# A change to a kernel

A Trainium2 kernel in raw Bass. Each change is traced through the code before it is run; then its result is given, and at the end why.

## The inputs

From the reference program:

~~~python
kernel_name = 'mk_macaron_d1_jaxref_r8_874bb7'
~~~

The reference program's inputs, by name, type and shape:

~~~text
L0_attn_x: float32 [4, 512, 128]
L0_attn_attn_W: float32 [128, 256]
L0_attn_attn_b: float32 [256]
L0_attn_freq_W: float32 [256, 64]
L0_attn_freq_b: float32 [64]
L0_attn_out_W: float32 [128, 128]
L0_attn_out_b: float32 [128]
L0_attn_proj_W: float32 [128, 128]
L0_attn_proj_b: float32 [128]
L0_attn_identity: float32 [128]
L0_ffn_norm_weight: float32 [128]
L0_ffn_router_w: float32 [8, 128]
L0_ffn_router_b: float32 [8]
L0_ffn_fc1_w: float32 [8, 512, 128]
L0_ffn_fc1_b: float32 [8, 512]
L0_ffn_fc2_w: float32 [8, 128, 512]
L0_ffn_fc2_b: float32 [8, 128]
~~~

## The kernel

This version passes the check below. Parts that the changes do not touch are left out, as marked.

~~~python
from contextlib import ExitStack
import numpy as np
import concourse.bass as bass
from concourse import mybir
BATCHES, SEQ, C = 4, 512, 128
P = 128
TOKENS = BATCHES * SEQ
TILES = TOKENS // P
TPB = SEQ // P
EXPERTS, FF = 8, 512
CAP = TOKENS // EXPERTS
FT = FF // P
CT = CAP // P
NF = 64
STEPS = (SEQ - 1).bit_length()
PAD = SEQ // 2
# ... lines 17 to 22 stand in the diff
SHIFTS = [26, 22, 18, 14, 10, 6, 2, 0]
SEGS = P // EXPERTS
# ... lines 25 to 28 left out
I32 = mybir.dt.int32
U32 = mybir.dt.uint32
# ... lines 31 to 37 stand in the diff
    f = np.zeros((P, CF_WIDTH), np.float32)
    at = {k: slice(o, o + w) for k, (o, w) in CF.items()}
# ... lines 40 to 42 left out
    f[:, at["below"]] = (e[:, None] == e[None]) & (g[:, None] < g[None])
    f[:, at["same"]] = e[:, None] == e[None]
# ... lines 45 to 54 stand in the diff
        i[:, DIGITS + d] = s
    i[:, DIGITS - 1] = np.where(g < 4, g, 0x40000000)
    return f, i
class Chain:
    def __init__(self, eng, sem):
        self.eng, self.sem, self.n, self.base = eng, sem, 0, 0
    def mark(self, ins):
        ins.then_inc(self.sem, 1)
        self.n += 1
    def wait(self):
        self.eng.wait_ge(self.sem, self.base + self.n)
    def link(self, ins):
        self.mark(ins)
        self.wait()
def build(nc, x, attn_w, attn_b, freq_w, freq_b, out_w, out_b, proj_w, proj_b, identity,
          norm_w, router_wt, router_b, blob, fc2_b, const_f, const_i, out):
    ctx = ExitStack()
    with ctx:
        def sb(name, shape, dt=F32):
            return ctx.enter_context(nc.sbuf_tensor(name, shape, dt))
        def sem(name):
            return ctx.enter_context(nc.semaphore(name))
        rows_dram = [nc.dram_tensor(f"rows{k}", [TOKENS, ROW], F32, kind="Internal").ap() for k in range(2)]
        acc_dram = [nc.dram_tensor(f"acc{k}", [TOKENS, C], F32, kind="Internal").ap() for k in range(2)]
        cf = sb("cf", [P, CF_WIDTH])
        ci = sb("ci", [P, 2 * DIGITS], I32)
        def const(name):
            o, w = CF[name]
            return cf[:, o:o + w]
        ident = const("ident")
        xres = sb("xres", [P, TILES, C])
        normed = sb("normed", [P, TILES, ROW])
        stats = sb("stats", [P, TILES, 6])
# ... lines 88 to 93 stand in the diff
        normed_t = sb("normed_t", [P, 2, SEQ])
        logits = sb("logits", [P, TILES, EXPERTS])
# ... lines 96 to 99 left out
        prob_et = sb("prob_et", [P, EXPERTS, TILES])
        prob_wide = sb("prob_wide", [P, TILES, EXPERTS, SEGS])
        prefix = sb("prefix", [P, 1], I32)
        cand = sb("cand", [P, 1], I32)
        digit = sb("digit", [P, 1], I32)
        passing = sb("passing", [P, 1])
        enough = sb("enough", [P, 1], BF16)
        compared = sb("compared", [P, TOKENS], BF16)
        prob_t = sb("prob_t", [P, P])
        above = sb("above", [P, P])
        equal = sb("equal", [P, P])
        equal_rank = sb("equal_rank", [P, P])
# ... lines 112 to 127 stand in the diff
        gate_sum = sb("gate_sum", [P, TILES])
        gate_cap = sb("gate_cap", [P, TILES])
# ... lines 130 to 141 stand in the diff
        attn_b_sb = sb("attn_b_sb", [P, 2])
        freq_in = sb("freq_in", [P, 2, NF])
        freq_sb = sb("freq_sb", [P, 2, 2, NF])
        out_w_sb = sb("out_w_sb", [P, C])
        proj_w_sb = sb("proj_w_sb", [P, C])
        ident_col = sb("ident_col", [P, 1])
        rows3 = sb("rows3", [3, 3, C])
        rest3 = sb("rest3", [3, 2, 3 * C])
        parts3 = sb("parts3", [3, 3, 3 * C], BF16)
        pick3 = sb("pick3", [3, 2, 3 * C])
        bias3 = sb("bias3", [3, 3, C], BF16)
# ... lines 153 to 160 left out
        z_rec = sb("z_rec", [P, 2, TPB])
        gated = sb("gated", [P, 2, SEQ])
# ... lines 163 to 184 stand in the diff
        a_qv = sem("a_qv")
        a_f = sem("a_f")
        a_turns = sem("a_turns")
        a_frac = sem("a_frac")
        a_waves = sem("a_waves")
# ... lines 190 to 194 left out
        a_proj = sem("a_proj")
        a_res = sem("a_res")
        block = ctx.enter_context(nc.Block())
        x_tiles = x.rearrange("b (t p) c -> p (b t) c", p=P)
        out_tiles = out.rearrange("b (t p) c -> p (b t) c", p=P)
# ... lines 200 to 206 stand in the diff
            sp.dma_start(router_sb[:, :], router_wt).then_inc(s_const, 16)
            sp.dma_start(router_bias[:, :], router_b.rearrange("(a e) -> a e", a=1).to_broadcast([P, EXPERTS]))\
              .then_inc(s_const, 16)
            sp.dma_start(attn_w_sb[:, :], attn_w).then_inc(s_wts, 16)
            sp.dma_start(attn_b_sb[:, :], attn_b).then_inc(s_wts, 16)
# ... lines 212 to 221 left out
            def load_expert(f, e, par):
                sp.dma_start(weights[:, par, :], blob_e[bass.ds(e, 1), :, :].rearrange("a p n -> (a p) n"))\
                  .then_inc(f[f"weights{par}"], 16)
                sp.dma_start(fc2_bias[:, par, :], fc2_b[bass.ds(e, 1), :].to_broadcast([P, C]))\
                  .then_inc(f[f"weights{par}"], 16)
            for k in range(2):
                f = ffn[k]
                if k:
                    sp.wait_ge(ffn[0]["y"], EXPERTS)
                for par in range(2):
# ... lines 232 to 265 stand in the diff
                for c in range(CT):
# ... lines 267 to 293 stand in the diff
                    act.wait_ge(f["norm_ps"], b + 1)
                    if b >= 2:
# ... lines 296 to 301 stand in the diff
                for b in range(BATCHES):
                    tiles = slice(b * TPB, (b + 1) * TPB)
                    nc.scalar.activation(
                        prob_wide[:, tiles, :, :],
                        normed[:, tiles, C:ROW].rearrange("p t (e a) -> p t e a", a=1)
# ... lines 307 to 328 stand in the diff
                nc.scalar.activation(v[:, b, :], bank[3][:, :], ACT.Identity,
                                     bias=attn_b_sb[:, 1:2]).then_inc(a_qv, 1)
            def copy_q(b, u):
                act.wait_ge(a_qt, u + 1)
                nc.scalar.activation(q[:, b, PAD:PAD + SEQ], bank[b % 2][:, :], ACT.Copy).then_inc(a_q, 1)
# ... lines 334 to 357 left out
            ffn_act(1)
        @block.vector
# ... lines 360 to 396 stand in the diff
                    router_bias[:, :].rearrange("p (a e) -> p a e", a=1).to_broadcast([P, TILES, EXPERTS]), ALU.add))
                link(nc.vector.tensor_reduce(tok_max[:, :], logits[:, :, :], X, ALU.max))
                nc.vector.tensor_tensor(logits[:, :, :], logits[:, :, :], over_tiles(tok_max[:, :]),
                                        ALU.subtract).then_inc(f["centred"], 1)
# ... lines 401 to 403 left out
                nc.vector.tensor_tensor(normed[:, :, C:ROW], expd[:, :, :], over_tiles(tok_rec[:, :]),
                                        ALU.mult).then_inc(f["prob"], 1)
                nc.vector.tensor_tensor(
                    prob_et[:, :, :], expd[:, :, :].rearrange("p t e -> p e t"),
                    tok_rec[:, :].rearrange("p (a t) -> p a t", a=1).to_broadcast([P, EXPERTS, TILES]),
# ... lines 409 to 429 stand in the diff
                                                   accum_out=tile_cnt[:, 0:1]))
                nc.vector.tensor_scalar(equal[:, :], prob_t[:, :], thr, None, ALU.is_equal, ALU.add,
                                        accum_out=tile_cnt[:, 1:2]).then_inc(f["cnt"], 1)
                dve.wait_ge(f["cnt"], 1)
# ... lines 434 to 440 left out
                nc.vector.scalar_tensor_tensor(picked[:, :], picked_eq[:, :], 1.0, above[:, :], ALU.mult, ALU.add,
                                               accum_out=tile_cnt[:, 2:3]).then_inc(f["pcnt"], 1)
                dve.wait_ge(f["pcnt"], 1)
# ... lines 444 to 539 stand in the diff
                    dve.wait_ge(a_waves, u - 1)
                nc.vector.scalar_tensor_tensor(frac[:, b % 2, :], turns[:, b % 2, :], -ROUND, quad[:, b % 2, :],
                                               ALU.add, ALU.subtract).then_inc(a_frac, 1)
# ... lines 543 to 564 left out
                    unit_norm((b - 1) % BATCHES, u - 1)
            assert chain.n == n0 + per
# ... lines 567 to 585 stand in the diff
                for t in range(TPB):
                    ins = nc.tensor.transpose(bank[b % 2][:, t * P:(t + 1) * P], normed[:, b * TPB + t, 0:C], ident)
                ins.then_inc(ready, 1)
            def ffn_pe(k):
                f = ffn[k]
                def logit_tiles(b):
                    pe.wait_ge(f["norm_t"], b + 1)
                    for t in range(TPB):
                        g = b * TPB + t
                        ins = nc.tensor.matmul(bank[2][:, g * EXPERTS:(g + 1) * EXPERTS],
                                               normed_t[:, b % 2, t * P:(t + 1) * P], router_sb[:, :],
                                               start=True, stop=True)
# ... lines 598 to 603 stand in the diff
                logit_tiles(BATCHES - 1)
                pe.wait_ge(f["prob_et"], 1)
                nc.tensor.transpose(bank[0][:, 0:P], prob_et[:, :, :].rearrange("p e t -> p (e t)"), ident)\
                    .then_inc(f["prob_ps"], 1)
                for b in range(BATCHES):
                    pe.wait_ge(f["wide"], b + 1)
                    for t in range(TPB):
# ... lines 611 to 617 stand in the diff
                pe.wait_ge(f["cnt"], 1)
                nc.tensor.matmul(bank[1][:, 8:9], const("same"), tile_cnt[:, 0:1], start=True, stop=True)
                nc.tensor.matmul(bank[1][:, 9:10], const("below"), tile_cnt[:, 1:2], start=True, stop=True)\
                    .then_inc(f["cnt_ps"], 1)
                pe.wait_ge(f["pcnt"], 1)
                nc.tensor.matmul(bank[1][:, 16:17], const("below"), tile_cnt[:, 2:3], start=True, stop=True)\
                    .then_inc(f["pcnt_ps"], 1)
# ... lines 625 to 685 stand in the diff
                    pe.wait_ge(a_qv, b)
                for h in range(2):
                    ins = nc.tensor.matmul(bank[2 + h][:, :], attn_w_sb[:, h * C:(h + 1) * C], normed_t[:, b % 2, :],
# ... lines 689 to 717 left out
            def back(b, u, first=False):
                pe.wait_ge(a_qtok, u + 1)
                if not first:
                    pe.wait_ge(a_q, u - 1)
# ... lines 722 to 728 stand in the diff
                    scanned(u - 1, u - 1, first=u < 3)
# ... lines 730 to 762 left out
        fc1_b.reshape(EXPERTS, FT, P).transpose(0, 2, 1)], axis=2).reshape(EXPERTS * P, BLOB)
# ... lines 764 to 777 left out
~~~

## The check

Each version is built for the chip and then run in the instruction-level simulator with its race detector on. The run must end, and the outputs must be finite and agree with the reference within bounds. A version can fail by a data race, a semaphore race, a deadlock, NaN or inf, wrong values, a read of memory that it has not written, or a refusal by the build. The simulator fills memory that was never written with NaN and refuses most reads of bytes that still belong to an earlier tile.

## Change 1, to the kernel above

~~~diff
--- before.py
+++ after.py
@@ -17,6 +17,7 @@
 ROW = C + EXPERTS
 BLOB = FF + FT * C + FT
 LN_EPS, RMS_EPS, MM_EPS, GATE_EPS = 1e-5, 1e-5, 1e-6, 1e-9
+PER_TURN = float(1.0 / (2.0 * np.pi))
 ROUND = 1.5 * 2.0**23
 TWO_PI = 6.283185
 DIGITS = 8
@@ -31,7 +32,7 @@
 X = mybir.AxisListType.X
 CF = {}
 for _name, _width in (("ident", P), ("below", P), ("same", P), ("tile_of", TILES), ("slot", CAP), ("part", CT),
-                      ("parity", 2), ("third", 3), ("quarter", P), ("base", 1)):
+                      ("half", CT), ("parity", 2), ("third", 3), ("quarter", P), ("base", 2)):
     CF[_name] = (sum(w for _, w in CF.values()), _width)
 CF_WIDTH = sum(w for _, w in CF.values())
 def constant_tables():
@@ -45,10 +46,11 @@
     f[:, at["tile_of"]] = g[:, None] == np.arange(TILES)[None]
     f[:, at["slot"]] = np.arange(CAP)[None]
     f[:, at["part"]] = p[:, None] + P * np.arange(CT)[None]
+    f[:, at["half"]] = f[:, at["part"]] + 0.5
     f[:, at["parity"]] = (e % 2)[:, None] == np.arange(2)[None]
     f[:, at["third"]] = p[:, None] == np.arange(3)[None]
     f[:, at["quarter"]] = (np.arange(P) >= NF)[None] * 0.25
-    f[:, at["base"]] = (g * P)[:, None]
+    f[:, at["base"]] = (g * P)[:, None] * f[:, at["parity"]]
     i = np.zeros((P, 2 * DIGITS), np.int32)
     for d, s in enumerate(SHIFTS):
         i[:, d] = g << s
@@ -88,6 +90,7 @@
         mv = sb("mv", [P, TILES, 2])
         newton = sb("newton", [P, 3, TILES])
         newton_b = sb("newton_b", [P, TILES])
+        shift_by = sb("shift_by", [P, TILES])
         norm_col = sb("norm_col", [P, 1])
         router_sb = sb("router_sb", [P, EXPERTS])
         router_bias = sb("router_bias", [P, EXPERTS])
@@ -112,16 +115,16 @@
         picked_eq = sb("picked_eq", [P, P])
         picked = sb("picked", [P, P])
         rank = sb("rank", [P, P])
-        ranks_bf = sb("ranks_bf", [P, P], BF16)
+        ranks_bf = sb("ranks_bf", [P, 2, P], BF16)
         tile_cnt = sb("tile_cnt", [P, 3])
         allowed = sb("allowed", [P, 1])
         picked_end = sb("picked_end", [P, 1])
-        first_slot = sb("first_slot", [P, 1])
-        own = sb("own", [P, 2, CAP])
-        owner = sb("owner", [P, 2, CAP], BF16)
+        own = sb("own", [P, CAP])
+        owner = sb("owner", [P, CAP], BF16)
         gates_t = sb("gates_t", [P, P])
         same_bf = sb("same_bf", [P, P], BF16)
-        before = sb("before", [P, EXPERTS * CT, P], BF16)
+        before = sb("before", [P, P], BF16)
+        before_act = sb("before_act", [P, P])
         token_in = sb("token_in", [P, EXPERTS * CT])
         token_f = sb("token_f", [P, EXPERTS * CT])
         token_i = sb("token_i", [P, EXPERTS * CT], I32)
@@ -130,12 +133,11 @@
         gate_rec = sb("gate_rec", [P, TILES])
         weights = sb("weights", [P, 2, BLOB])
         fc2_bias = sb("fc2_bias", [P, 2, C])
-        taken = sb("taken", [P, 2, CT, ROW])
-        slot_gate = sb("slot_gate", [P, EXPERTS, CT])
+        taken = sb("taken", [P, EXPERTS, CT, ROW])
         taken_t = sb("taken_t", [P, 2, CAP])
         hidden = sb("hidden", [P, 2, FT, CAP])
         y_sum = sb("y_sum", [P, 2, CT, C])
-        y_gated = sb("y_gated", [P, 2, CT, C])
+        y_gated = sb("y_gated", [P, 4, CT, C])
         acc_sb = sb("acc_sb", [P, TILES, C])
         zeros = sb("zeros", [P, TPB * C])
         attn_w_sb = sb("attn_w_sb", [P, 2 * C])
@@ -163,22 +165,27 @@
         quad = ctx.enter_context(nc.psum_tensor("quad", [P, 4, SEQ], F32))
         bank = [ctx.enter_context(nc.psum_tensor(f"bank{i}", [P, SEQ], F32)) for i in range(4)]
         s_const = sem("s_const")
-        s_x = sem("s_x")
+        s_x = [sem(f"s_x{b}") for b in range(BATCHES)]
         s_wts = sem("s_wts")
         s_zeros = sem("s_zeros")
         s_setup = sem("s_setup")
+        s_attn_setup = sem("s_attn_setup")
         s_out = sem("s_out")
         s_dve = sem("s_dve")
         ffn = []
         for k in range(2):
             f = {}
-            for n in ("normed", "norm_ps", "norm_t", "logit", "centred", "exp", "prob", "cand_ps", "prob_t",
-                      "enough", "digit_ps", "cnt", "cnt_ps", "pcnt", "pcnt_ps", "owner", "rank_ps", "token",
-                      "gates", "gsum_ps", "gsum", "rows", "take_ps", "take_t", "hid_ps", "hid", "y_ps", "y", "acc",
-                      "back", "done", "prob_et", "prob_ps", "wide", "weights0", "weights1", "taken0", "taken1", "ranked"):
+            for n in ("normed", "normed_act", "shift", "norm_ps", "norm_t", "logit", "centred", "exp", "prob",
+                      "prob_et", "prob_ps", "prob_t", "wide", "cand_ps", "enough", "digit_ps", "cnt", "cnt_ps",
+                      "pcnt", "pcnt_ps", "owner", "rank_ps", "token_act", "token", "gates", "gsum_ps", "rows",
+                      "take_ps", "take_t", "hid_ps", "hid", "y_ps", "y", "acc", "res",
+                      "weights0", "weights1", *(f"taken{e}" for e in range(EXPERTS)),
+                      *(f"back{b}" for b in range(BATCHES))):
                 f[n] = sem(f"s{k}_{n}")
             ffn.append(f)
+        a_shift = sem("a_shift")
         a_normed = sem("a_normed")
+        a_normed_act = sem("a_normed_act")
         a_norm_ps = sem("a_norm_ps")
         a_norm_t = sem("a_norm_t")
         a_qv_ps = sem("a_qv_ps")
@@ -200,7 +207,9 @@
         blob_e = blob.rearrange("(e p) n -> e p n", p=P)
         @block.sync
         def _(sp):
-            sp.dma_start(xres[:, :, :], x_tiles).then_inc(s_x, 16)
+            for b in range(BATCHES):
+                tiles = slice(b * TPB, (b + 1) * TPB)
+                sp.dma_start(xres[:, tiles, :], x_tiles[:, tiles, :]).then_inc(s_x[b], 16)
             sp.dma_start(cf[:, :], const_f).then_inc(s_const, 16)
             sp.dma_start(ci[:, :], const_i).then_inc(s_const, 16)
             sp.dma_start(norm_col[:, :], norm_w.rearrange("(p a) -> p a", a=1)).then_inc(s_const, 16)
@@ -232,34 +241,39 @@
                     load_expert(f, par, par)
                 sp.wait_ge(f["prob"], 1)
                 sp.dma_start(rows_dram[k].rearrange("(t p) n -> p t n", p=P), normed[:, :, :]).then_inc(f["rows"], 16)
-                with sp.Fori(1, EXPERTS // 2) as i:
-                    for par in range(2):
-                        sp.wait_ge(f["y"], i * 2 + (par - 1))
-                        load_expert(f, i * 2 + par, par)
+                for e in range(2, EXPERTS):
+                    sp.wait_ge(f["y"], e - 1)
+                    load_expert(f, e, e % 2)
                 sp.wait_ge(f["acc"], 16 * BATCHES + 32 * EXPERTS)
                 for b in range(BATCHES):
-                    sp.dma_start(acc_sb[:, b * TPB:(b + 1) * TPB, :],
-                                 acc_dram[k].rearrange("(t p) c -> p t c", p=P)[:, b * TPB:(b + 1) * TPB, :])\
-                      .then_inc(f["back"], 16)
-            sp.wait_ge(ffn[1]["done"], 1)
-            sp.dma_start(out_tiles, xres[:, :, :]).then_inc(s_out, 16)
-            sp.wait_ge(s_out, 16)
+                    tiles = slice(b * TPB, (b + 1) * TPB)
+                    sp.dma_start(acc_sb[:, tiles, :], acc_dram[k].rearrange("(t p) c -> p t c", p=P)[:, tiles, :])\
+                      .then_inc(f[f"back{b}"], 16)
+            for b in range(BATCHES):
+                tiles = slice(b * TPB, (b + 1) * TPB)
+                sp.wait_ge(ffn[1]["res"], b + 1)
+                sp.dma_start(out_tiles[:, tiles, :], xres[:, tiles, :]).then_inc(s_out, 16)
+            sp.wait_ge(s_out, 16 * BATCHES)
         @block.gpsimd
         def _(pool):
             nc.gpsimd.memset(zeros[:, :], 0.0).then_inc(s_zeros, 1)
             nc.gpsimd.memset(ones3[:, :], 1.0).then_inc(s_setup, 1)
+            pool.wait_ge(s_wts, 16 * 10)
+            nc.gpsimd.tensor_copy(q[:, :, 0:PAD], ident_col[:, :].rearrange("p (a b) -> p a b", a=1)
+                                  .to_broadcast([P, BATCHES, PAD])).then_inc(s_attn_setup, 1)
             pool.wait_ge(s_zeros, 1)
             for k in range(2):
                 for b in range(BATCHES):
                     pool.dma_start(acc_dram[k].rearrange("(p t) c -> p (t c)", p=P)[:, b * TPB * C:(b + 1) * TPB * C],
                                    zeros[:, :]).then_inc(ffn[k]["acc"], 16)
             def gather(f, k, e):
+                pool.wait_ge(f["token"], e // 2 + 1)
                 for c in range(CT):
                     n = e * CT + c
                     nc.gpsimd.indirect_dma_start(
-                        out=taken[:, e % 2, c, :], out_offset=None, in_=rows_dram[k],
+                        out=taken[:, e, c, :], out_offset=None, in_=rows_dram[k],
                         in_offset=bass.IndirectOffsetOnAxis(ap=token_i[:, n:n + 1], axis=0))\
-                      .then_inc(f[f"taken{e % 2}"], 16)
+                      .then_inc(f[f"taken{e}"], 16)
             def scatter(f, k, e):
                 pool.wait_ge(f["acc"], 16 * BATCHES + 32 * e)
                 pool.wait_ge(f["y"], e + 1)
@@ -267,27 +281,30 @@
                     n = e * CT + c
                     nc.gpsimd.indirect_dma_start(
                         out=acc_dram[k], out_offset=bass.IndirectOffsetOnAxis(ap=token_i[:, n:n + 1], axis=0),
-                        in_=y_gated[:, e % 2, c, :], in_offset=None, compute_op=ALU.add).then_inc(f["acc"], 16)
+                        in_=y_gated[:, e % 4, c, :], in_offset=None, compute_op=ALU.add).then_inc(f["acc"], 16)
             for k in range(2):
                 f = ffn[k]
-                pool.wait_ge(f["token"], 1)
                 pool.wait_ge(f["rows"], 16)
-                gather(f, k, 0)
-                gather(f, k, 1)
+                ahead = 4
+                for e in range(ahead):
+                    gather(f, k, e)
                 for e in range(EXPERTS):
-                    if e + 2 < EXPERTS:
-                        pool.wait_ge(f["take_t"], e + 1)
-                        gather(f, k, e + 2)
                     scatter(f, k, e)
-                if k:
-                    break
-                pool.wait_ge(s_wts, 16 * 10)
-                nc.gpsimd.tensor_copy(q[:, :, 0:PAD], ident_col[:, :].rearrange("p (a b) -> p a b", a=1)
-                                      .to_broadcast([P, BATCHES, PAD])).then_inc(s_setup, 1)
+                    if e + ahead < EXPERTS:
+                        gather(f, k, e + ahead)
         @block.scalar
         def _(act):
+            def normalise_odd(b, ready):
+                for g in range(b * TPB + 1, (b + 1) * TPB, 2):
+                    ins = nc.scalar.activation(normed[:, g, 0:C], xres[:, g, :], ACT.Identity,
+                                               bias=shift_by[:, g:g + 1], scale=newton[:, 1, g:g + 1])
+                ins.then_inc(ready, 1)
             def ffn_act(k):
                 f = ffn[k]
+                nc.scalar.preload_act_table(ACT.Exp)
+                act.wait_ge(f["shift"], 1)
+                normalise_odd(0, f["normed_act"])
+                normalise_odd(1, f["normed_act"])
                 if k == 0:
                     act.wait_ge(s_const, 16 * 5)
                 for b in range(BATCHES):
@@ -296,6 +313,8 @@
                         act.wait_ge(f["logit"], b - 1)
                     nc.scalar.activation(normed_t[:, b % 2, :], bank[b % 2][:, :], ACT.Copy, scale=norm_col[:, 0:1])\
                       .then_inc(f["norm_t"], 1)
+                    if b < 2:
+                        normalise_odd(b + 2, f["normed_act"])
                 act.wait_ge(f["centred"], 1)
                 nc.scalar.activation(expd[:, :, :], logits[:, :, :], ACT.Exp).then_inc(f["exp"], 1)
                 act.wait_ge(f["prob"], 1)
@@ -307,22 +326,33 @@
                         .to_broadcast([P, TPB, EXPERTS, SEGS]), ACT.Copy).then_inc(f["wide"], 1)
                 act.wait_ge(f["prob_ps"], 1)
                 nc.scalar.activation(prob_t[:, :], bank[0][:, 0:P], ACT.Copy).then_inc(f["prob_t"], 1)
-                with act.Fori(0, EXPERTS // 2) as i:
-                    for par in range(2):
-                        for half in range(2):
-                            act.wait_ge(f["hid_ps"], i * 4 + (2 * par + half + 1))
-                            for t in range(2):
-                                ft = 2 * half + t
-                                ins = nc.scalar.activation(
-                                    hidden[:, par, ft, :], quad[:, 2 * par + half, t * CAP:(t + 1) * CAP], ACT.Gelu,
-                                    bias=weights[:, par, FF + FT * C + ft:FF + FT * C + ft + 1])
-                            ins.then_inc(f["hid"], 1)
+                for n in range(4):
+                    act.wait_ge(f["rank_ps"], n + 1)
+                    ins = nc.scalar.activation(before_act[:, 0:P - 1], quad[:, n, 3 * P:4 * P - 1], ACT.Sign,
+                                               bias=const("half")[:, 1:2], scale=-1.0,
+                                               accum_out=token_in[:, 4 * n + 3:4 * n + 4])
+                    ins.then_inc(f["token_act"], 1)
+                for e in range(EXPERTS):
+                    for half in range(2):
+                        act.wait_ge(f["hid_ps"], 2 * e + half + 1)
+                        for t in range(2):
+                            ft = 2 * half + t
+                            ins = nc.scalar.activation(
+                                hidden[:, e % 2, ft, :], quad[:, 2 * (e % 2) + half, t * CAP:(t + 1) * CAP], ACT.Gelu,
+                                bias=weights[:, e % 2, FF + FT * C + ft:FF + FT * C + ft + 1])
+                        ins.then_inc(f["hid"], 1)
             ffn_act(0)
+            nc.scalar.preload_act_table(ACT.Sin)
+            act.wait_ge(a_shift, 1)
+            normalise_odd(0, a_normed_act)
+            normalise_odd(1, a_normed_act)
             for b in range(BATCHES):
                 act.wait_ge(a_norm_ps, b + 1)
                 if b >= 2:
                     act.wait_ge(a_qv_ps, b - 1)
                 nc.scalar.activation(normed_t[:, b % 2, :], bank[b % 2][:, :], ACT.Copy).then_inc(a_norm_t, 1)
+                if b < 2:
+                    normalise_odd(b + 2, a_normed_act)
                 act.wait_ge(a_qv_ps, b + 1)
                 nc.scalar.activation(q[:, b, PAD:PAD + SEQ], bank[2][:, :], ACT.Identity,
                                      bias=attn_b_sb[:, 0:1])
@@ -360,37 +390,36 @@
         def _(dve):
             chain = Chain(dve, s_dve)
             link = chain.link
-            def token_stats(tiles):
-                for g in tiles:
-                    link(nc.vector.bn_stats(stats[:, g, :], xres[:, g, :]))
-                for g in tiles:
-                    ins = nc.vector.bn_aggr(mv[:, g, :], stats[:, g, :])
-                    chain.mark(ins)
+            def token_stats(b):
+                for g in range(b * TPB, (b + 1) * TPB):
+                    chain.mark(nc.vector.bn_stats(stats[:, g, :], xres[:, g, :]))
                 chain.wait()
-            def inverse_root(mul, add):
+                for g in range(b * TPB, (b + 1) * TPB):
+                    chain.mark(nc.vector.bn_aggr(mv[:, g, :], stats[:, g, :]))
+            def inverse_root(mul, add, ready):
                 val, y, y2 = newton[:, 0, :], newton[:, 1, :], newton[:, 2, :]
                 link(nc.vector.tensor_scalar(val, mv[:, :, 1], mul, add, ALU.mult, ALU.add))
                 link(nc.vector.tensor_scalar(y.bitcast(I32), val.bitcast(I32), -0.5, 1597463007.0,
                                              ALU.mult, ALU.add))
-                for _ in range(4):
+                for _ in range(3):
                     link(nc.vector.tensor_tensor(y2, y, y, ALU.mult))
                     link(nc.vector.scalar_tensor_tensor(newton_b[:, :], y2, -0.5, val, ALU.mult, ALU.mult))
                     link(nc.vector.scalar_tensor_tensor(y, newton_b[:, :], 1.5, y, ALU.add, ALU.mult))
-            def normalise(ready, per):
-                for g in range(TILES):
-                    ins = nc.vector.tensor_scalar(normed[:, g, 0:C], xres[:, g, :], mv[:, g, 0:1],
-                                                  newton[:, 1, g:g + 1], ALU.subtract, ALU.mult)
-                    if g % per == per - 1:
-                        ins.then_inc(ready, 1)
+                nc.vector.scalar_tensor_tensor(shift_by[:, :], mv[:, :, 0], -1.0, y, ALU.mult, ALU.mult)\
+                    .then_inc(ready, 1)
+            def normalise_even(ready):
+                for b in range(BATCHES):
+                    for g in range(b * TPB, (b + 1) * TPB, 2):
+                        ins = nc.vector.tensor_scalar(normed[:, g, 0:C], xres[:, g, :], mv[:, g, 0:1],
+                                                      newton[:, 1, g:g + 1], ALU.subtract, ALU.mult)
+                    ins.then_inc(ready, 1)
             def over_tiles(a):
                 return a.rearrange("p (t a) -> p t a", a=1).to_broadcast([P, TILES, EXPERTS])
             def ffn_dve(k):
                 f = ffn[k]
-                token_stats(range(TILES))
-                inverse_root(1.0 + RMS_EPS, LN_EPS * RMS_EPS)
-                normalise(f["normed"], TPB)
-                if k == 0:
-                    dve.wait_ge(s_const, 16 * 5)
+                chain.wait()
+                inverse_root(1.0 + RMS_EPS, LN_EPS * RMS_EPS, f["shift"])
+                normalise_even(f["normed"])
                 dve.wait_ge(f["logit"], BATCHES)
                 link(nc.vector.tensor_tensor(
                     logits[:, :, :], bank[2][:, 0:P].rearrange("p (t e) -> p t e", e=EXPERTS),
@@ -409,21 +438,24 @@
                     ALU.mult).then_inc(f["prob_et"], 1)
                 link(nc.vector.memset(prefix[:, :], 0))
                 dve.wait_ge(f["cand_ps"], 1)
-                n0, per = chain.n, 4
-                with dve.Fori(0, DIGITS) as d:
-                    chain.base = d * per
-                    link(nc.vector.tensor_tensor(cand[:, :], prefix[:, :], ci[:, bass.ds(d, 1)], ALU.bitwise_or))
+                link(nc.vector.tensor_tensor(cand[:, :], prefix[:, :], ci[:, 0:1], ALU.bitwise_or))
+                for d in range(DIGITS):
                     link(nc.vector.tensor_scalar(compared[:, :], quad[:, :, :].rearrange("p a b -> p (a b)"),
                                                  cand[:, :].bitcast(F32), None, ALU.is_ge, ALU.add,
                                                  accum_out=passing[:, :]))
                     nc.vector.tensor_scalar(enough[:, :], passing[:, :], float(CAP), None, ALU.is_ge)\
                         .then_inc(f["enough"], 1)
+                    last = d == DIGITS - 1
+                    if not last:
+                        link(nc.vector.tensor_tensor(cand[:, :], prefix[:, :], ci[:, d + 1:d + 2], ALU.bitwise_or))
                     dve.wait_ge(f["digit_ps"], d + 1)
                     link(nc.vector.tensor_scalar(digit[:, :], bank[1][:, 0:1], -1.0, None, ALU.add))
-                    link(nc.vector.scalar_tensor_tensor(prefix[:, :], digit[:, :], ci[:, bass.ds(d + DIGITS, 1)],
-                                                        prefix[:, :], ALU.logical_shift_left, ALU.bitwise_or))
-                assert chain.n == n0 + per, chain.n - n0
-                chain.base, chain.n = 0, n0 + per * DIGITS
+                    shift = ci[:, DIGITS + d:DIGITS + d + 1]
+                    if not last:
+                        chain.mark(nc.vector.scalar_tensor_tensor(cand[:, :], digit[:, :], shift, cand[:, :],
+                                                                  ALU.logical_shift_left, ALU.bitwise_or))
+                    link(nc.vector.scalar_tensor_tensor(prefix[:, :], digit[:, :], shift, prefix[:, :],
+                                                        ALU.logical_shift_left, ALU.bitwise_or))
                 thr = prefix[:, :].bitcast(F32)
                 dve.wait_ge(f["prob_t"], 1)
                 chain.mark(nc.vector.tensor_scalar(above[:, :], prob_t[:, :], thr, None, ALU.is_gt, ALU.add,
@@ -444,96 +476,99 @@
                 nc.vector.tensor_tensor(gates_t[:, :], prob_t[:, :], picked[:, :], ALU.mult).then_inc(f["gates"], 1)
                 link(nc.vector.tensor_tensor_scan(rank[:, :], picked[:, :], picked[:, :], 0.0, ALU.add, ALU.bypass))
                 dve.wait_ge(f["pcnt_ps"], 1)
-                link(nc.vector.tensor_copy(first_slot[:, :], bank[1][:, 16:17]))
-                link(nc.vector.tensor_tensor(picked_end[:, :], first_slot[:, :], tile_cnt[:, 2:3], ALU.add))
-                link(nc.vector.tensor_scalar(ranks_bf[:, 0:P - 1], rank[:, 0:P - 1], first_slot[:, :], None, ALU.add))
-                link(nc.vector.tensor_copy(ranks_bf[:, P - 1:P], const("base")))
+                first_slot = bank[1][:, 16:17]
                 for par in range(2):
-                    link(nc.vector.tensor_scalar(own[:, par, :], const("slot"), picked_end[:, :],
-                                                 const("parity")[:, par:par + 1], ALU.is_lt, ALU.mult))
-                    nc.vector.scalar_tensor_tensor(owner[:, par, :], const("slot"), first_slot[:, :], own[:, par, :],
-                                                   ALU.is_ge, ALU.mult).then_inc(f["owner"], 1)
+                    nc.vector.tensor_scalar(ranks_bf[:, par, 0:P - 1], rank[:, 0:P - 1], first_slot,
+                                            const("parity")[:, par:par + 1], ALU.add, ALU.mult)
+                link(nc.vector.tensor_tensor(picked_end[:, :], first_slot, tile_cnt[:, 2:3], ALU.add))
+                link(nc.vector.tensor_scalar(own[:, :], const("slot"), picked_end[:, :], None, ALU.is_lt))
+                nc.vector.scalar_tensor_tensor(owner[:, :], const("slot"), first_slot, own[:, :],
+                                               ALU.is_ge, ALU.mult).then_inc(f["owner"], 1)
                 for n in range(4):
+                    cols = slice(4 * n, 4 * n + 4)
                     dve.wait_ge(f["rank_ps"], n + 1)
-                    ranks = quad[:, n, :].rearrange("p (a b t) -> p a b t", a=2, b=CT)
-                    chain.mark(nc.vector.tensor_copy(token_f[:, 4 * n:4 * n + 4].rearrange("p (a b) -> p a b", a=2),
-                                                     ranks[:, :, :, P - 1]))
-                    for c in range(CT):
-                        dst = before[:, 4 * n:4 * n + 4, 0:P - 1].rearrange("p (a b) t -> p a b t", b=CT)[:, :, c, :]
-                        chain.mark(nc.vector.tensor_scalar(dst, ranks[:, :, c, 0:P - 1], const("part")[:, c:c + 1],
-                                                           None, ALU.is_le))
-                chain.wait()
-                link(nc.vector.tensor_reduce(token_in[:, :], before[:, :, 0:P - 1], X, ALU.add))
-                nc.vector.tensor_tensor(token_i[:, :], token_f[:, :], token_in[:, :], ALU.add).then_inc(f["token"], 1)
+                    ranks = quad[:, n, :].rearrange("p (m t) -> p m t", t=P)
+                    chain.mark(nc.vector.tensor_copy(token_f[:, cols], ranks[:, :, P - 1]))
+                    for m in range(3):
+                        chain.mark(nc.vector.tensor_scalar(
+                            before[:, 0:P - 1], ranks[:, m, 0:P - 1], const("part")[:, m % CT:m % CT + 1], None,
+                            ALU.is_le, ALU.add, accum_out=token_in[:, 4 * n + m:4 * n + m + 1]))
+                    dve.wait_ge(f["token_act"], n + 1)
+                    last_in = token_in[:, 4 * n + 3:4 * n + 4]
+                    link(nc.vector.tensor_scalar(last_in, last_in, 0.5, (P - 1) / 2, ALU.mult, ALU.add))
+                    nc.vector.tensor_tensor(token_i[:, cols], token_f[:, cols], token_in[:, cols],
+                                            ALU.add).then_inc(f["token"], 1)
                 dve.wait_ge(f["gsum_ps"], 1)
                 link(nc.vector.tensor_scalar(gate_cap[:, :], bank[3][:, 0:TILES], GATE_EPS, None, ALU.max))
                 link(nc.vector.reciprocal(gate_rec[:, :], gate_cap[:, :]))
                 link(nc.vector.tensor_scalar(gate_sum[:, :], gate_rec[:, :], 0.5, None, ALU.mult))
-                def evacuate(e, par):
+                def evacuate(e):
                     dve.wait_ge(f["take_ps"], e + 1)
-                    nc.vector.tensor_scalar(taken_t[:, par, :], bank[par][:, 0:CAP], norm_col[:, 0:1], None,
-                                            ALU.mult)
-                    nc.vector.tensor_copy(slot_gate[:, bass.ds(e, 1), :].rearrange("p a c -> p (a c)"),
-                                          taken[:, par, :, bass.ds(e + C, 1)].rearrange("p c a -> p (c a)"))\
-                        .then_inc(f["take_t"], 1)
-                def output(e, par, i):
+                    nc.vector.tensor_scalar(taken_t[:, e % 2, :], bank[e % 2][:, 0:CAP], norm_col[:, 0:1], None,
+                                            ALU.mult).then_inc(f["take_t"], 1)
+                def output(e):
                     dve.wait_ge(f["y_ps"], e + 1)
-                    dve.wait_ge(f["acc"], e * 32 + (16 * BATCHES - 32))
+                    if e >= 4:
+                        dve.wait_ge(f["acc"], 16 * BATCHES + 32 * (e - 3))
                     link(nc.vector.tensor_tensor(
-                        y_sum[:, par, :, :], bank[2 + par][:, 0:CAP].rearrange("p (a c) -> p a c", a=CT),
-                        fc2_bias[:, par, :].rearrange("p (a c) -> p a c", a=1).to_broadcast([P, CT, C]), ALU.add))
+                        y_sum[:, e % 2, :, :], bank[2 + e % 2][:, 0:CAP].rearrange("p (a c) -> p a c", a=CT),
+                        fc2_bias[:, e % 2, :].rearrange("p (a c) -> p a c", a=1).to_broadcast([P, CT, C]), ALU.add))
                     for c in range(CT):
-                        ins = nc.vector.tensor_scalar(y_gated[:, par, c, :], y_sum[:, par, c, :],
-                                                      slot_gate[:, bass.ds(e, 1), c], None, ALU.mult)
+                        ins = nc.vector.tensor_scalar(y_gated[:, e % 4, c, :], y_sum[:, e % 2, c, :],
+                                                      taken[:, e, c, C + e:C + e + 1], None, ALU.mult)
                     ins.then_inc(f["y"], 1)
-                evacuate(0, 0)
-                evacuate(1, 1)
-                n0, per = chain.n, 2
-                with dve.Fori(0, EXPERTS // 2 - 1) as i:
-                    chain.base = i * per
-                    for par in range(2):
-                        evacuate(i * 2 + (par + 2), par)
-                        output(i * 2 + par, par, i)
-                chain.base, chain.n = 0, n0 + per * (EXPERTS // 2 - 1)
-                for par in range(2):
-                    output(EXPERTS - 2 + par, par, 0)
-                for b in range(BATCHES):
-                    dve.wait_ge(f["back"], 16 * BATCHES)
-                    for g in range(b * TPB, (b + 1) * TPB):
-                        ins = nc.vector.scalar_tensor_tensor(xres[:, g, :], acc_sb[:, g, :], gate_sum[:, g:g + 1],
-                                                             xres[:, g, :], ALU.mult, ALU.add)
+                if k == 0:
+                    attention_setup()
+                evacuate(0)
+                for e in range(1, EXPERTS):
+                    evacuate(e)
+                    if e >= 2:
+                        output(e - 2)
+                output(EXPERTS - 2)
+                output(EXPERTS - 1)
+            def residual(k, b):
+                f = ffn[k]
+                dve.wait_ge(f[f"back{b}"], 16)
+                for g in range(b * TPB, (b + 1) * TPB):
+                    ins = nc.vector.scalar_tensor_tensor(xres[:, g, :], acc_sb[:, g, :], gate_sum[:, g:g + 1],
+                                                         xres[:, g, :], ALU.mult, ALU.add)
+                    if g < (b + 1) * TPB - 1:
                         chain.mark(ins)
-                chain.wait()
-            dve.wait_ge(s_wts, 16 * 10)
-            link(nc.vector.tensor_scalar(
-                freq_sb[:, :, :, :].rearrange("p h d n -> p (h d) n"),
-                freq_in[:, :, :].rearrange("p h (d n) -> p h d n", d=1).to_broadcast([P, 2, 2, NF]),
-                float(1.0 / (2.0 * np.pi)), None, ALU.mult)) if False else None
-            for h in range(2):
-                for d in range(2):
-                    nc.vector.tensor_scalar(freq_sb[:, h, d, :], freq_in[:, h, :], float(1.0 / (2.0 * np.pi)), None,
-                                            ALU.mult)
+                ins.then_inc(f["res"], 1)
+                dve.wait_ge(f["res"], b + 1)
+            def attention_setup():
+                dve.wait_ge(s_wts, 16 * 10)
+                for h in range(2):
+                    for d in range(2):
+                        nc.vector.tensor_scalar(freq_sb[:, h, d, :], freq_in[:, h, :], PER_TURN, None, ALU.mult)
+                link(nc.vector.tensor_scalar(rows3[:, 0, :], rows3[:, 0, :], PER_TURN, None, ALU.mult))
+                link(nc.vector.tensor_tensor(rows3[:, 0, :], rows3[:, 0, :], const("quarter")[0:3, :], ALU.add))
+                rows_flat = rows3[:, :, :].rearrange("p a c -> p (a c)")
+                link(nc.vector.tensor_copy(parts3[:, 0, :], rows_flat))
+                link(nc.vector.tensor_tensor(rest3[:, 0, :], rows_flat, parts3[:, 0, :], ALU.subtract))
+                link(nc.vector.tensor_copy(parts3[:, 1, :], rest3[:, 0, :]))
+                link(nc.vector.tensor_tensor(rest3[:, 1, :], rest3[:, 0, :], parts3[:, 1, :], ALU.subtract))
+                link(nc.vector.tensor_copy(parts3[:, 2, :], rest3[:, 1, :]))
+                third = const("third")
+                link(nc.vector.tensor_scalar(pick3[:, 0, :], parts3[:, 0, :], third[0:3, 0:1], None, ALU.mult))
+                link(nc.vector.scalar_tensor_tensor(pick3[:, 1, :], parts3[:, 1, :], third[0:3, 1:2], pick3[:, 0, :],
+                                                    ALU.mult, ALU.add))
+                nc.vector.scalar_tensor_tensor(bias3[:, :, :].rearrange("p a c -> p (a c)"), parts3[:, 2, :],
+                                               third[0:3, 2:3], pick3[:, 1, :], ALU.mult, ALU.add)\
+                    .then_inc(s_attn_setup, 1)
+            for b in range(BATCHES):
+                dve.wait_ge(s_x[b], 16)
+                token_stats(b)
             dve.wait_ge(s_const, 16 * 5)
-            link(nc.vector.tensor_scalar(rows3[:, 0, :], rows3[:, 0, :], float(1.0 / (2.0 * np.pi)), None, ALU.mult))
-            link(nc.vector.tensor_tensor(rows3[:, 0, :], rows3[:, 0, :], const("quarter")[0:3, :], ALU.add))
-            rows_flat = rows3[:, :, :].rearrange("p a c -> p (a c)")
-            link(nc.vector.tensor_copy(parts3[:, 0, :], rows_flat))
-            link(nc.vector.tensor_tensor(rest3[:, 0, :], rows_flat, parts3[:, 0, :], ALU.subtract))
-            link(nc.vector.tensor_copy(parts3[:, 1, :], rest3[:, 0, :]))
-            link(nc.vector.tensor_tensor(rest3[:, 1, :], rest3[:, 0, :], parts3[:, 1, :], ALU.subtract))
-            link(nc.vector.tensor_copy(parts3[:, 2, :], rest3[:, 1, :]))
-            third = const("third")
-            link(nc.vector.tensor_scalar(pick3[:, 0, :], parts3[:, 0, :], third[0:3, 0:1], None, ALU.mult))
-            link(nc.vector.scalar_tensor_tensor(pick3[:, 1, :], parts3[:, 1, :], third[0:3, 1:2], pick3[:, 0, :],
-                                                ALU.mult, ALU.add))
-            link(nc.vector.scalar_tensor_tensor(bias3[:, :, :].rearrange("p a c -> p (a c)"), parts3[:, 2, :],
-                                                third[0:3, 2:3], pick3[:, 1, :], ALU.mult, ALU.add))
+            nc.vector.tensor_copy(ranks_bf[:, :, P - 1], const("base"))
             nc.vector.tensor_copy(same_bf[:, :], const("same")).then_inc(s_setup, 1)
-            dve.wait_ge(s_x, 16)
             ffn_dve(0)
-            token_stats(range(TILES))
-            inverse_root(1.0, LN_EPS)
-            normalise(a_normed, TPB)
+            for b in range(BATCHES):
+                residual(0, b)
+                token_stats(b)
+            chain.wait()
+            inverse_root(1.0, LN_EPS, a_shift)
+            normalise_even(a_normed)
             def fractions(b, u, first=False):
                 dve.wait_ge(a_turns, u + 1)
                 if not first:
@@ -567,19 +602,24 @@
             chain.base, chain.n = 0, n0 + per * (STEPS - 1)
             units = STEPS * BATCHES
             unit_norm(3, units - 1)
+            def add_projected(b):
+                dve.wait_ge(a_proj, b + 1)
+                link(nc.vector.tensor_tensor(
+                    xres[:, b * TPB:(b + 1) * TPB, :], bank[2 + b % 2][:, :].rearrange("p (t c) -> p t c", c=C),
+                    xres[:, b * TPB:(b + 1) * TPB, :], ALU.add))
+                token_stats(b)
             for b in range(BATCHES):
                 dve.wait_ge(a_q, units - BATCHES + b + 1)
                 if b >= 2:
                     dve.wait_ge(a_proj, b - 1)
                 nc.vector.tensor_tensor(gated[:, b % 2, :], q[:, b, PAD:PAD + SEQ], v[:, b, :],
                                         ALU.mult).then_inc(a_gated, 1)
-                dve.wait_ge(a_proj, b + 1)
-                chain.mark(nc.vector.tensor_tensor(
-                    xres[:, b * TPB:(b + 1) * TPB, :], bank[2 + b % 2][:, :].rearrange("p (t c) -> p t c", c=C),
-                    xres[:, b * TPB:(b + 1) * TPB, :], ALU.add))
-            chain.wait()
+                if b >= 1:
+                    add_projected(b - 1)
+            add_projected(BATCHES - 1)
             ffn_dve(1)
-            nc.vector.engine_nop().then_inc(ffn[1]["done"], 1)
+            for b in range(BATCHES):
+                residual(1, b)
         @block.tensor
         def _(pe):
             def transposes(b, ready, ps_free=None):
@@ -598,6 +638,7 @@
                     ins.then_inc(f["logit"], 1)
                 for b in range(BATCHES):
                     pe.wait_ge(f["normed"], b + 1)
+                    pe.wait_ge(f["normed_act"], b + 1)
                     transposes(b, f["norm_ps"])
                     if b >= 1:
                         logit_tiles(b - 1)
@@ -611,7 +652,7 @@
                         ins = nc.tensor.transpose(quad[:, b, t * P:(t + 1) * P],
                                                   prob_wide[:, b * TPB + t, :, :].rearrange("p e j -> p (e j)"), ident)
                 ins.then_inc(f["cand_ps"], 1)
-                with pe.Fori(0, DIGITS) as d:
+                for d in range(DIGITS):
                     pe.wait_ge(f["enough"], d + 1)
                     nc.tensor.matmul(bank[1][:, 0:1], same_bf[:, :], enough[:, :], start=True, stop=True)\
                         .then_inc(f["digit_ps"], 1)
@@ -625,61 +666,55 @@
                 pe.wait_ge(f["gates"], 1)
                 nc.tensor.matmul(bank[3][:, 0:TILES], gates_t[:, :], const("tile_of"), start=True, stop=True)\
                     .then_inc(f["gsum_ps"], 1)
-                pe.wait_ge(f["owner"], 2)
+                pe.wait_ge(f["owner"], 1)
                 for e in range(EXPERTS):
                     quarter = slice(32 * (e // 2), 32 * (e // 2) + 32)
                     for c in range(CT):
                         n = e * CT + c
                         ins = nc.tensor.matmul(quad[:, n // 4, (n % 4) * P:(n % 4 + 1) * P],
-                                               owner[quarter, e % 2, c * P:(c + 1) * P], ranks_bf[quarter, :],
+                                               owner[quarter, c * P:(c + 1) * P], ranks_bf[quarter, e % 2, :],
                                                start=True, stop=True)
                     if e % 2:
                         ins.then_inc(f["rank_ps"], 1)
-                def take(par, arrived):
-                    pe.wait_ge(f[f"taken{par}"], arrived)
+                def take(e):
+                    pe.wait_ge(f[f"taken{e}"], 32)
                     for c in range(CT):
-                        ins = nc.tensor.transpose(bank[par][:, c * P:(c + 1) * P], taken[:, par, c, 0:C], ident)
+                        ins = nc.tensor.transpose(bank[e % 2][:, c * P:(c + 1) * P], taken[:, e, c, 0:C], ident)
                     ins.then_inc(f["take_ps"], 1)
-                def fc1(e, par, arrived):
+                def fc1(e):
                     pe.wait_ge(f["take_t"], e + 1)
-                    pe.wait_ge(f[f"weights{par}"], arrived)
+                    pe.wait_ge(f[f"weights{e % 2}"], 32 * (e // 2 + 1))
                     for ft in range(FT):
-                        ins = nc.tensor.matmul(quad[:, 2 * par + ft // 2, (ft % 2) * CAP:(ft % 2 + 1) * CAP],
-                                               weights[:, par, ft * P:(ft + 1) * P], taken_t[:, par, :],
+                        ins = nc.tensor.matmul(quad[:, 2 * (e % 2) + ft // 2, (ft % 2) * CAP:(ft % 2 + 1) * CAP],
+                                               weights[:, e % 2, ft * P:(ft + 1) * P], taken_t[:, e % 2, :],
                                                start=True, stop=True)
                         if ft % 2:
                             ins.then_inc(f["hid_ps"], 1)
-                def fc2(e, par):
+                def fc2(e):
                     for c in range(CT):
                         for ft in range(FT):
                             if c == 0 and ft % 2 == 0:
-                                pe.wait_ge(f["hid"], e * 2 + (ft // 2 + 1))
-                            ins = nc.tensor.matmul(bank[2 + par][:, c * P:(c + 1) * P],
-                                                   hidden[:, par, ft, c * P:(c + 1) * P],
-                                                   weights[:, par, FF + ft * C:FF + (ft + 1) * C],
+                                pe.wait_ge(f["hid"], 2 * e + ft // 2 + 1)
+                            ins = nc.tensor.matmul(bank[2 + e % 2][:, c * P:(c + 1) * P],
+                                                   hidden[:, e % 2, ft, c * P:(c + 1) * P],
+                                                   weights[:, e % 2, FF + ft * C:FF + (ft + 1) * C],
                                                    start=ft == 0, stop=ft == FT - 1)
                     ins.then_inc(f["y_ps"], 1)
-                pe.wait_ge(f["token"], 1)
-                take(0, 32)
-                fc1(0, 0, 32)
-                take(1, 32)
-                pe.wait_ge(f["gsum_ps"], 1)
-                with pe.Fori(0, EXPERTS // 2 - 1) as i:
-                    fc1(i * 2 + 1, 1, i * 32 + 32)
-                    take(0, i * 32 + 64)
-                    fc2(i * 2, 0)
-                    fc1(i * 2 + 2, 0, i * 32 + 64)
-                    take(1, i * 32 + 64)
-                    fc2(i * 2 + 1, 1)
-                last = EXPERTS // 2
-                fc1(EXPERTS - 1, 1, 32 * last)
-                fc2(EXPERTS - 2, 0)
-                fc2(EXPERTS - 1, 1)
+                pe.wait_ge(f["token"], 4)
+                take(0)
+                for e in range(EXPERTS):
+                    if e + 1 < EXPERTS:
+                        take(e + 1)
+                    fc1(e)
+                    if e:
+                        fc2(e - 1)
+                fc2(EXPERTS - 1)
             pe.wait_ge(s_const, 16 * 5)
             pe.wait_ge(s_setup, 2)
             ffn_pe(0)
             for b in range(BATCHES):
                 pe.wait_ge(a_normed, b + 1)
+                pe.wait_ge(a_normed_act, b + 1)
                 transposes(b, a_norm_ps)
                 pe.wait_ge(a_norm_t, b + 1)
                 if b:
@@ -722,7 +757,7 @@
                 for t in range(TPB):
                     ins = nc.tensor.transpose(bank[b % 2][:, t * P:(t + 1) * P], q_tok[:, b % 2, t, :], ident)
                 ins.then_inc(a_qt, 1)
-            pe.wait_ge(s_setup, 3)
+            pe.wait_ge(s_attn_setup, 2)
             for u in range(BATCHES):
                 phases(u, u, 1, first=True)
                 if u >= 1:
~~~

### Trace

1. Hunks in order.
- Constants: `PER_TURN`; `half` added; `base` is two wide and parity-masked.
- Buffers: `shift_by`, `before_act` new; `ranks_bf` [P,2,P]; `own`, `owner`, `before` shrink; `taken` per expert; `y_gated` four slots; `slot_gate`, `first_slot` removed.
- Semaphores: `s_x[b]`, `s_attn_setup`, `a_shift`, `a_normed_act`; the `ffn` name list is rewritten.
- SP: per-batch loads and stores, unrolled expert loop, `back{b}`, `res`.
- Pool: `q` pad copy moved first; four gathers ahead.
- ACT: `normalise_odd`, table preloads, a `Sign` count from `quad`, unrolled Gelu.
- DVE: statistics, three Newton steps, digit loop, rank and token block, `evacuate`, `output`, `residual`, `attention_setup`, `add_projected`.
- PE: new waits, unrolled expert loop.

2. Semaphore names. Removed: `gsum`, `back`, `done`, `ranked`. No printed line uses them afterwards; lines 434 to 440 are left out. Per FFN: 28 named, 8 `taken`, 4 `back`, so 40, twice 80, plus about 30 others. The Trainium skill's overview gives 256 per core, of which some are reserved, so the count should fit.

3. Setup. `s_setup` now gets `ones3` and `same_bf`, total 2, matching `pe.wait_ge(s_setup, 2)`. `s_attn_setup` gets the `q` copy and `bias3`, total 2, matching its wait. `ranks_bf[:, :, P - 1]` is written after `s_const` reaches 80. PE reads it after `owner`, raised by a much later DVE instruction.

4. Normalisation. `shift_by` is written after the last linked `y`. ACT waits `f["shift"]` and reads `shift_by` and `newton[:, 1]`. Is `xres` ordered for ACT? DVE waited `s_x[b]` before `shift`, so yes. `normed_act` counts 1, 2 before the loop, then 3 at b=0 and 4 at b=1. PE at b=2 needs 3, which needs only `norm_ps` 1, so no cycle forms. `token_stats` leaves `bn_aggr` marked, and `chain.wait()` opens `ffn_dve`. The attention rewrite of `normed` follows `residual(0, b)`, which follows all scatters and therefore the rows DMA.

5. Digit loop. `cand` for d+1 is written as `prefix | ci[d+1]` after the linked compare of d. It is then OR-ed with `digit << shift`, giving the new prefix OR `ci[d+1]`, as before. The mark on `cand` is covered by the following `link`. PE's next write to `bank[1][:, 0:1]` waits `enough` d+2, which follows the linked `digit` read.

6. Rank values. Before, `owner` carried the parity mask; now `ranks_bf[:, par]` carries it, with `base` masked in column 127. The product over a 32-partition quarter is unchanged. `first_slot` is now a PSUM pointer scalar, or one PSUM tensor input in `picked_end`. The Trainium skill's PSUM page allows one PSUM tensor input and does not count pointer scalars. The two unmarked `ranks_bf` writes precede a linked instruction and the `owner` increment on the same FIFO queue. For column m=3, c=1: `Sign(half - rank)` sums to (le − gt) over 127 entries; times 0.5 plus 63.5 gives le, since le + gt = 127. The arithmetic agrees.

7. Rank reads of `quad[:, n]`. `quad` is [P, 4, 512] fp32, so `quad[:, n, :]` is 2 KiB per partition: one bank. PE raises `rank_ps` to n+1 after experts 2n and 2n+1 fill it.
- ACT: `act.wait_ge(f["rank_ps"], n + 1)`, then reads `quad[:, n, 3 * P:4 * P - 1]`, columns 384 to 510, all 128 partitions.
- DVE: `dve.wait_ge(f["rank_ps"], n + 1)`, then reads `ranks[:, :, P - 1]` (columns 127, 255, 383, 511) and `ranks[:, m, 0:P - 1]` for m = 0, 1, 2.
Does anything separate the two engines? `dve.wait_ge(f["token_act"], n + 1)` stands after DVE's four reads, so it orders nothing before them. ACT waits on no DVE semaphore in this loop; its earlier waits, `prob` and `prob_ps`, predate these reads. At n=0 one increment releases both engines onto the same bank and the same quadrants. The same holds at n=1, 2 and 3. The Trainium skill's PSUM page states that any two engines on one bank and quadrant collide, a ScalarE read with a VectorE read included, even at disjoint columns, and that colliding readers get wrong data. The previous version had only DVE reading here. This is an unordered PSUM bank conflict, present on every schedule.

8. Neighbours in the same block. ACT writes `before_act[:, 0:P - 1]` four times with only `rank_ps` waits between; DVE writes `before` three times per trip with marks but no waits. These are same-engine overwrites of scratch that nothing reads, a second possible report of the same class. `token_in` columns are disjoint between engines, and `last_in` is read after `token_act`. The `link` on `last_in` covers the marked writes before `token_i`.

9. Gathers and scatters. `gather(e)` waits `token` ≥ e//2+1, the trip that writes columns 2e and 2e+1. `taken{e}` reaches 32 from two DMAs. Pool order is gathers 0 to 3, scatter 0, gather 4, scatter 1, and so on. PE order is take0, take1, fc1(0), take2, fc1(1), fc2(0), take3. DVE order is ev0, ev1, ev2, out0, ev3, out1. `y` 1 needs `take_ps` 3 and `y_ps` 1, both reachable. take4 needs gather 4, after scatter 0, after `y` 1. ev4 comes after out1, so take4 is reachable. fc1(2) needs weights0 at 64, loaded after `y` ≥ 1, also reachable. At the end fc1(7) needs `y` ≥ 6: out5 follows ev7, and take7 needs scatter 3, after `y` 4, while fc2(5) precedes take7's successor fc1(6) ... checked in order: e=6 issues take7, fc1(6), fc2(5); e=7 issues fc1(7). out5 needs `y_ps` 6 from fc2(5), issued before fc1(7). fc1(6) needs `y` ≥ 5: out4 follows ev6 and fc2(4), both earlier. No deadlock.

10. Slot reuse. take(e+1) overwrites `bank[(e+1)%2]` after fc1(e−1) waited `take_t` e, that is ev(e−1). fc2(e) overwrites `bank[2 + e%2]` after fc1(e) waited on weights loaded after `y` ≥ e−1, that is out(e−2). fc2(1) writes `bank[3]` after `take_t`, which follows the `gate_cap` read. `y_gated` slot e%4 waits `acc` ≥ 64 + 32(e−3): at e=4, 96 means scatter 0 done, and scatters are serialized by their own `acc` wait. fc1(0) overwrites `quad` after `token` 4, which follows `token_act` 4.

11. Tail. `acc` ends at 64 + 256. `res` counts 1 to 4, and each store waits b+1. In `add_projected`, bank 2+b%2 is reused at b+2: `gated(b+2)` is issued after `add_projected(b)` (during trip b+1); the PE lines are left out. SBUF: `taken` grows by about 6.5 KiB while `before` drops about 4 KiB, a small change.

12. Weighing. Counts, arithmetic and slot reuse close. The build could refuse `preload_act_table`, `Sign` with `accum_out` or a PSUM scalar, but no printed line shows this. The unordered ACT and DVE reads of one `quad` bank in step 7 are met in the first FFN at n=0, before any later fault. The forecast is a PSUM bank conflict reported as a data race.

Verdict before the run: it fails with a data race (chance of passing: 22 in 100).

### Result

The version failed with a data race.

~~~text
RaceCondition: Single-core race (core 0)
WRITE(before) without proper synchronization with prior op WRITE(before) which is DVE instruction #125, but this WRITE is only synchronized with DVE instructions through #123.
Prior Instruction I-878 : DVE TensorScalarPtr out=[dt.bfloat16@before_set:[[128, 128], [1, 127]], dt.float32@token_in_set:[[16, 128], [1, 1]]] in=[dt.float32@quad_set:[[2048, 128], [1, 127]], dt.float32@cf_set+656:[[795, 128], [1, 1]]] op0=AluOpType.is_le reverse0=False op1=AluOpType.add reverse1=False apply_transpose=False is_tensor_scalar_addr=False is_scalar_tensor_tensor=False is_tensor_tensor_scan=False negate_second_output=False  update:S[s_dve]++1
Current Instruction I-879 : DVE TensorScalarPtr out=[dt.bfloat16@before_set:[[128, 128], [1, 127]], dt.float32@token_in_set+1:[[16, 128], [1, 1]]] in=[dt.float32@quad_set+128:[[2048, 128], [1, 127]], dt.float32@cf_set+657:[[795, 128], [1, 1]]] op0=AluOpType.is_le reverse0=False op1=AluOpType.add reverse1=False apply_transpose=False is_tensor_scalar_addr=False is_scalar_tensor_tensor=False is_tensor_tensor_scan=False negate_second_output=False  update:S[s_dve]++1
~~~

## Trying a fix

Step 8 found this fault. In the message, I-878 (m = 0) and I-879 (m = 1) both write `before`; the prior write is DVE instruction #125, waits reach only #123. Each unawaited write needs its own row; `before_act` has the same slip on ACT.

~~~diff
--- before.py
+++ after.py
@@ -124,6 +124,6 @@
         gates_t = sb("gates_t", [P, P])
         same_bf = sb("same_bf", [P, P], BF16)
-        before = sb("before", [P, P], BF16)
-        before_act = sb("before_act", [P, P])
+        before = sb("before", [P, 3, P], BF16)
+        before_act = sb("before_act", [P, 4, P])
         token_in = sb("token_in", [P, EXPERTS * CT])
         token_f = sb("token_f", [P, EXPERTS * CT])
@@ -329,5 +329,5 @@
                 for n in range(4):
                     act.wait_ge(f["rank_ps"], n + 1)
-                    ins = nc.scalar.activation(before_act[:, 0:P - 1], quad[:, n, 3 * P:4 * P - 1], ACT.Sign,
+                    ins = nc.scalar.activation(before_act[:, n, 0:P - 1], quad[:, n, 3 * P:4 * P - 1], ACT.Sign,
                                                bias=const("half")[:, 1:2], scale=-1.0,
                                                accum_out=token_in[:, 4 * n + 3:4 * n + 4])
@@ -492,5 +492,5 @@
                     for m in range(3):
                         chain.mark(nc.vector.tensor_scalar(
-                            before[:, 0:P - 1], ranks[:, m, 0:P - 1], const("part")[:, m % CT:m % CT + 1], None,
+                            before[:, m, 0:P - 1], ranks[:, m, 0:P - 1], const("part")[:, m % CT:m % CT + 1], None,
                             ALU.is_le, ALU.add, accum_out=token_in[:, 4 * n + m:4 * n + m + 1]))
                     dve.wait_ge(f["token_act"], n + 1)
~~~

The three DVE outputs of a trip are disjoint, and the `link` on `last_in` covers their marks before the next trip. ACT gets four disjoint rows; its second FFN follows `token`, `hid_ps` and later waits. The two buffers add 512 and 1536 bytes per partition, likely within space. No count changes. The remaining risk is a fault hidden so far, such as step 7's shared `quad` bank or one in left-out lines. Chance of passing: 77 in 100.

The patched version failed with a data race.

~~~text
PsumBankConflict: PSUM bank conflict (core 0): Activation READ(quad) and the earlier DVE READ(quad) both use PSUM bank 0, partitions 0-31, and nothing orders them: the earlier instruction is DVE instruction #127 and engine Activation is only synchronized with DVE instructions through #123. Two engines may not access one 2048-byte PSUM bank within the same 32-partition quadrant at the same time, reads included and whether or not their bytes overlap (here partitions 0-127 on DVE and 0-127 on Activation): the bank is one single-ported RAM per partition and the hardware does not arbitrate. On trn2 the NEFF runs to completion and NRT reports TRAINIUM_NC_ERROR_TYPE_PSUM_COLLISION (NRT_EXEC_COMPLETED_WITH_ERR, code 1004), a colliding read can return corrupted data and a colliding Activation or DVE write is mostly dropped; measured for every pairing of a PE write, an Activation read or write and a DVE read or write in one block, clean across quadrants and across banks. Order the two with a semaphore wait, or put them on different banks. (neuron-cc's scheduler fences such pairs, in a pass con
~~~

### A second try, on top of the first

The first cause held and its fault is gone; the run now stops at the one that step 7 found. An Activation read and the earlier DVE read, DVE instruction #127, share `quad` bank 0; Activation is ordered with DVE only through #123. Both engines leave on `rank_ps` n + 1, and the change moved block m = 3 to ACT while DVE kept the rest. The wait on `token_act` stands after the DVE reads and orders none of them. It has to stand before the first one. `Sign` carries the `token_act` increment, so its completion shows that ACT has left bank n. Moving this existing wait needs no new semaphore and closes no cycle, as ACT waits only on `rank_ps` here; ACT may still take bank n + 1 while DVE reads bank n. The message is cut in its last sentence.

~~~diff
--- before.py
+++ after.py
@@ -488,4 +488,5 @@
                     cols = slice(4 * n, 4 * n + 4)
                     dve.wait_ge(f["rank_ps"], n + 1)
+                    dve.wait_ge(f["token_act"], n + 1)
                     ranks = quad[:, n, :].rearrange("p (m t) -> p m t", t=P)
                     chain.mark(nc.vector.tensor_copy(token_f[:, cols], ranks[:, :, P - 1]))
@@ -494,5 +495,4 @@
                             before[:, m, 0:P - 1], ranks[:, m, 0:P - 1], const("part")[:, m % CT:m % CT + 1], None,
                             ALU.is_le, ALU.add, accum_out=token_in[:, 4 * n + m:4 * n + m + 1]))
-                    dve.wait_ge(f["token_act"], n + 1)
                     last_in = token_in[:, 4 * n + 3:4 * n + 4]
                     link(nc.vector.tensor_scalar(last_in, last_in, 0.5, (P - 1) / 2, ALU.mult, ALU.add))
~~~

Every DVE read of bank n now follows ACT's one read of it, for all four n and in both FFNs. ACT never waits on DVE inside this loop, so the wait ends. `last_in` keeps its order, and PE's next write to `quad` waits `token` 4, after both readers. Other printed PSUM reuse recounts clean. What remains is a further hidden fault in the large change, or in left-out lines. Chance of passing: 79 in 100.

The patched version passed the check.

The run confirms both repairs under the check; the patched version was not run on a chip. The moved wait cures the bank conflict, while the separate rows only remove an overlap in scratch that no printed line reads, and so only quiet the check. Given up: ACT and DVE on one `quad` bank together. "Every DVE read of bank n now follows ACT's one read" holds only inside the rank block: digit-loop compares precede it, and the Gelu also reads `quad`.

## Why change 1 failed

By the first message, a DVE write over the bytes of an earlier DVE write needs proper synchronization, such as a wait or an explicit drain; queue order is not accepted. Before the change each marked write had its own slice of `before`. No printed line reads `before`, so that pair troubles only the checker. For the shared bank, the Trainium skill's PSUM page and the second message ask for an order between engines, reads included; DVE alone read `quad` here before.

The trace in hindsight. The outcome was forecast rightly, by a cause ranked wrongly. Step 8 named the one reported first, but called it only a possible report.

Step 12 is false in "The forecast is a PSUM bank conflict" and in placing that conflict before any later fault: the first report was the overlap of step 8. Step 7's conflict was real; the run of the first try reported it once the overlap was gone.

The runs settle step 12's doubt: the build accepted `preload_act_table`, `Sign` with `accum_out` and the PSUM scalar. Step 2's count is false: the `ffn` list holds 37 plain names, so with 8 `taken` and 4 `back` it is 49 per FFN and 98 for both, not 40 and 80; with the others it still fits. Step 9's aside that fc2(5) precedes fc1(6) is also false, as the order it then lists shows: PE issues fc1(6) first. Its finding of no deadlock stands, and the patched version ran to its end. Steps 2 and 11 rested partly on left-out lines.

To carry over. When a change shrinks a scratch output so that a loop's instructions on one engine all write the same bytes, check for a wait between consecutive writes, or give each write its own bytes. `chain.mark` only increments, and the race detector reports the overlap even when nothing reads the buffer. When a change hands part of the accesses to one PSUM bank and quadrant to another engine, check that semaphore waits order the two engines there, reads included.
